# A change to a kernel

A Trainium2 kernel in Tile. Each change is traced through the code before it is run; then its result is given, and at the end why.

## The inputs

From the reference program:

~~~python
kernel_name = 'mk_xattn_ffn_d2_seqx_r4_0a30f8'
~~~

The reference program's inputs, by name, type and shape:

~~~text
x: float32 [16, 112, 256]
ctx_1024: float32 [16, 375, 256]
mask_BxS_bk1: bool [16, 112]
L0_xattn_Wq: float32 [256, 1024]
L0_xattn_Wk: float32 [256, 1024]
L0_xattn_Wv: float32 [256, 1024]
L0_xattn_Wo: float32 [1024, 256]
L0_xattn_bo: float32 [256]
L0_ffn_gate_w: float32 [2, 256]
L0_ffn_w1: float32 [2, 256, 1024]
L0_ffn_b1: float32 [2, 1024]
L0_ffn_w2: float32 [2, 1024, 256]
L0_ffn_b2: float32 [2, 256]
L0_ffn_sw1: float32 [256, 1024]
L0_ffn_sb1: float32 [1024]
L0_ffn_sw2: float32 [1024, 256]
L0_ffn_sb2: float32 [256]
L1_ffn_weight_int8: int8 [256, 256]
L1_ffn_weight_scale: float32 [256, 1]
L1_ffn_bias: float32 [256]
~~~

## The kernel

This version passes the check below.

~~~python
from contextlib import ExitStack
import concourse.bass as bass
import concourse.tile as tile
from concourse import bass_isa, mybir
from concourse._compat import with_exitstack
from concourse.masks import make_identity
F32 = mybir.dt.float32
I32 = mybir.dt.int32
BF16 = mybir.dt.bfloat16
I8 = mybir.dt.int8
U8 = mybir.dt.uint8
AF = mybir.ActivationFunctionType
ALU = mybir.AluOpType
AX = mybir.AxisListType
PSUM = bass.MemoryType.PSUM
P = 128
B, S, D = 16, 112, 256
SK = 375
KC, NKC = 125, 3
H, DH = 16, 64
INNER = H * DH
HID = 1024
DC = D // P
MC = INNER // P
FC = HID // P
GB = 2
NG = B // GB
GT = GB * S
EPS_LN = 1e-5
EPS_Q = 1e-5
NEG_BIG = 1e9
QSCALE = DH ** -0.5
ESCALE = D ** -0.5
ROUND = 1.5 * 2.0**23
UN = 4
UD = INNER // UN
WARM = 4
RSQRT_SEED = 0x5F3759DF
@with_exitstack
def tile_kernel(
    ctx: ExitStack,
    tc: tile.TileContext,
    x,
    ctx_in,
    mask_t,
    wq,
    wk,
    wv,
    wo,
    bo,
    gate_wt,
    w1,
    b1_t,
    w2,
    b2_t,
    sw1,
    sb1_t,
    sw2,
    sb2_t,
    wi8_t,
    wscale,
    bias,
    out,
):
    nc = tc.nc
    ctx.enter_context(tc.manual_schedule(engines={mybir.EngineType.PE}))
    wpool = ctx.enter_context(tc.tile_pool(name="weights", bufs=1))
    const = ctx.enter_context(tc.tile_pool(name="const", bufs=1))
    ctxp = ctx.enter_context(tc.tile_pool(name="ctx", bufs=6))
    tmp = ctx.enter_context(tc.tile_pool(name="tmp", bufs=2))
    small = ctx.enter_context(tc.tile_pool(name="small", bufs=4))
    first_att = ExitStack()
    awpool = first_att.enter_context(tc.tile_pool(name="att_weights", bufs=1))
    act = first_att.enter_context(tc.tile_pool(name="act", bufs=2))
    ps_sc = ctx.enter_context(tc.tile_pool(name="ps_sc", bufs=2, space=PSUM))
    ps_pp = ctx.enter_context(tc.tile_pool(name="ps_pp", bufs=1, space=PSUM))
    ps_pa = ctx.enter_context(tc.tile_pool(name="ps_pa", bufs=1, space=PSUM))
    ps_gen = ctx.enter_context(tc.tile_pool(name="ps_gen", bufs=2, space=PSUM))
    def gen(name):
        return ps_gen.tile([P, 512], F32, tag="gen", name=name)
    def turned(name):
        return ps_pp.tile([P, 512], F32, tag="pp", name=name)
    xall = const.tile([S, B, D], F32, tag="x", name="x")
    xs = [xall[:, b, :] for b in range(B)]
    ctx_nat = {}
    def load_ctx(b, again=False):
        t = ctxp.tile([KC, NKC, D], F32, tag="ctx_nat", name=f"ctx{b}_{int(again)}", bufs=3)
        nc.sync.dma_start(out=t, in_=ctx_in[b].rearrange("(c p) d -> p c d", p=KC))
        ctx_nat[b] = t
    def weight(src, name, dma, parts=1, pool=wpool):
        rows, cols = src.shape
        t = pool.tile([P, rows // P, cols], F32, tag=name, name=name)
        view = src.rearrange("(c p) n -> p c n", p=P)
        step = cols // parts
        for i in range(parts):
            sl = slice(i * step, (i + 1) * step)
            dma.dma_start(out=t[:, :, sl], in_=view[:, :, sl])
        return t
    t = ctxp.tile([KC, NKC, D], F32, tag="ctx_nat", name="ctx0_0", bufs=3)
    view = ctx_in[0].rearrange("(c p) d -> p c d", p=KC)
    nc.sync.dma_start(out=t[:S], in_=view[:S])
    nc.scalar.dma_start(out=xall[:, 0:2, :], in_=x[0:2].rearrange("b s d -> s b d"))
    nc.sync.dma_start(out=t[S:], in_=view[S:])
    ctx_nat[0] = t
    first_w = {
        n: awpool.tile([P, DC, INNER], F32, tag=n, name=n) for n in ("wk", "wq", "wv")
    }
    for k in range(UN):
        sl = slice(k * UD, (k + 1) * UD)
        for n, src, dma in (("wk", wk, nc.sync), ("wq", wq, nc.scalar), ("wv", wv, nc.sync)):
            dma.dma_start(
                out=first_w[n][:, :, sl], in_=src.rearrange("(c p) n -> p c n", p=P)[:, :, sl]
            )
        if k == 1:
            load_ctx(1)
    wk_sb, wq_sb, wv_sb = (first_w[n] for n in ("wk", "wq", "wv"))
    idle = tmp.tile([P, SK], F32, tag="e", name="idle", bufs=2)
    nc.vector.memset(idle, 0.0)
    pi = gen("pi")
    for _ in range(WARM):
        nc.tensor.matmul(pi[:, :SK], idle[:, :P], idle, start=True, stop=True)
    ident = const.tile([P, P], F32, tag="ident", name="ident")
    make_identity(nc, ident)
    ident16 = const.tile([P, P], BF16, tag="ident16", name="ident16")
    nc.vector.tensor_copy(ident16, ident)
    ones = const.tile([1, P], F32, tag="ones", name="ones")
    nc.vector.memset(ones, 1.0)
    def row_to_all(src, name):
        t = const.tile([S, D], F32, tag=name, name=name)
        nc.gpsimd.dma_start(out=t, in_=src.partition_broadcast(S))
        return t
    def small_const(src, name, dtype=F32):
        t = const.tile(list(src.shape), dtype, tag=name, name=name)
        nc.gpsimd.dma_start(out=t, in_=src)
        return t
    nc.sync.dma_start(out=xall[:, 2:4, :], in_=x[2:4].rearrange("b s d -> s b d"))
    bo_bc = row_to_all(bo, "bo")
    gw_sb = small_const(gate_wt, "gate")
    b1_sb = small_const(b1_t, "b1")
    sb1_sb = small_const(sb1_t, "sb1")
    b2_sb = small_const(b2_t, "b2")
    sb2_sb = small_const(sb2_t, "sb2")
    mask_sb = small_const(mask_t, "mask", I32)
    ws_bc = row_to_all(wscale, "wscale")
    bias_bc = row_to_all(bias, "bias")
    wi8_sb = tmp.tile([P, DC, D // 4], I32, tag="m1", name="wi8")
    nc.gpsimd.dma_start(out=wi8_sb, in_=wi8_t.rearrange("(c p) n -> p c n", p=P))
    wo_sb = weight(wo, "wo", nc.sync, 1, awpool)
    nc.sync.dma_start(out=xall[:, 4:, :], in_=x[4:].rearrange("b s d -> s b d"))
    sw1_sb = weight(sw1, "sw1", nc.sync)
    sw2_sb = weight(sw2, "sw2", nc.sync)
    w1_sb = [None, None]
    w2_sb = [None, None]
    for e in (1, 0):
        w1_sb[e] = weight(w1[e], f"w1_{e}", nc.sync)
        w2_sb[e] = weight(w2[e], f"w2_{e}", nc.sync)
    b2sum = const.tile([P, DC], F32, tag="b2sum", name="b2sum")
    nc.vector.tensor_tensor(b2sum, b2_sb[:, 0, :], b2_sb[:, 1, :], ALU.add)
    nc.vector.tensor_tensor(b2sum, b2sum, sb2_sb, ALU.add)
    negb = const.tile([S, B], F32, tag="negb", name="negb")
    nc.vector.tensor_scalar(negb, mask_sb.bitcast(U8), 1.0, NEG_BIG, ALU.subtract, ALU.mult)
    wi_sb = const.tile([P, DC, D], BF16, tag="wi", name="wi")
    nc.vector.tensor_copy(wi_sb, wi8_sb.bitcast(I8))
    def rsqrt(v, n, name):
        y = small.tile([S, n], F32, tag=f"rs_y{n}", name=f"y_{name}")
        t = small.tile([S, n], F32, tag=f"rs_t{n}", name=f"t_{name}")
        nc.vector.tensor_scalar(
            y.bitcast(I32), v.bitcast(I32), 1, None, ALU.logical_shift_right
        )
        nc.vector.tensor_scalar(
            y.bitcast(I32), y.bitcast(I32), -1.0, float(RSQRT_SEED), ALU.mult, ALU.add
        )
        for _ in range(3):
            nc.vector.tensor_tensor(t, y, y, ALU.mult)
            nc.vector.scalar_tensor_tensor(t, t, -0.5, v, ALU.mult, ALU.mult)
            nc.vector.scalar_tensor_tensor(y, t, 1.5, y, ALU.add, ALU.mult)
        return y
    def stats(bs, name):
        n = len(bs)
        mv = small.tile([S, n, 2], F32, tag=f"mv{n}", name=f"mv_{name}")
        for i, b in enumerate(bs):
            st = small.tile([S, 6], F32, tag="bn", name=f"bn_{name}_{i}")
            nc.vector.bn_stats(st, xs[b])
            nc.vector.bn_aggr(mv[:, i, :], st)
        v = small.tile([S, n], F32, tag=f"var{n}", name=f"var_{name}")
        nc.vector.tensor_scalar(v, mv[:, :, 1], EPS_LN, None, ALU.add)
        return mv, rsqrt(v, n, name)
    def normalize(b, mv, rstd, i, name):
        xn = tmp.tile([S, D], F32, tag="xn", name=f"xn_{name}_{b}", bufs=4)
        nc.vector.tensor_scalar(
            xn, xs[b], mv[:, i, 0:1], rstd[:, i : i + 1], ALU.subtract, ALU.mult
        )
        return xn
    def transposed(dst, src, name):
        pt = gen(f"pt_{name}")
        for c in range(DC):
            nc.tensor.transpose(
                pt[:, c * S : (c + 1) * S], src[:, c * P : (c + 1) * P], ident[:S, :S]
            )
        nc.scalar.copy(dst, pt[:, : DC * S].rearrange("p (c s) -> p c s", c=DC))
    ctxT, kT, vv, qT, xT0 = {}, {}, {}, {}, {}
    def ctxT_part(b, dc):
        if dc == 0:
            ctxT[b] = ctxp.tile([P, DC, SK], F32, tag="ctxT", name=f"ctxT{b}")
        pt = gen(f"pc_{b}_{dc}")
        for c in range(NKC):
            nc.tensor.transpose(
                pt[:, c * KC : (c + 1) * KC],
                ctx_nat[b][:, c, dc * P : (dc + 1) * P],
                ident[:KC, :KC],
            )
        nc.vector.tensor_copy(ctxT[b][:, dc, :], pt[:, :SK])
    def make_kT(b, m):
        pk = gen(f"pk_{b}_{m}")
        for dc in range(DC):
            nc.tensor.matmul(
                pk[:, :SK],
                wk_sb[:, dc, m * P : (m + 1) * P],
                ctxT[b][:, dc, :],
                start=(dc == 0),
                stop=(dc == DC - 1),
            )
        t = act.tile([P, SK], F32, tag="kT", name=f"kT_{b}_{m}", bufs=4)
        nc.scalar.copy(t, pk[:, :SK])
        kT[b, m] = t
    def make_v(b, k, cs):
        if cs[0] == 0:
            vv[b, k] = act.tile([KC, NKC, UD], F32, tag="v", name=f"v_{b}_{k}", bufs=2)
        pv = gen(f"pv_{b}_{k}_{cs[0]}")
        for n, c in enumerate(cs):
            for dc in range(DC):
                nc.tensor.matmul(
                    pv[:KC, n * UD : (n + 1) * UD],
                    ctxT[b][:, dc, c * KC : (c + 1) * KC],
                    wv_sb[:, dc, k * UD : (k + 1) * UD],
                    start=(dc == 0),
                    stop=(dc == DC - 1),
                )
        n = len(cs)
        nc.vector.tensor_copy(
            vv[b, k][:, cs[0] : cs[0] + n, :],
            pv[:KC, : n * UD].rearrange("p (c n) -> p c n", c=n),
        )
    norm0 = {}
    def q_norm(g):
        bs = range(g * GB, (g + 1) * GB)
        mv, rstd = stats(bs, f"l0_{g}")
        norm0[g] = [normalize(b, mv, rstd, i, "l0") for i, b in enumerate(bs)]
        for b in bs:
            nc.gpsimd.tensor_tensor(xs[b], xs[b], bo_bc, ALU.add)
    def q_turn(g, i):
        if i == 0:
            xT0[g] = act.tile([P, DC, GT], F32, tag="xT0", name=f"xT0_{g}", bufs=1)
        transposed(xT0[g][:, :, i * S : (i + 1) * S], norm0[g][i], f"x0_{g}_{i}")
    def make_q(g, m):
        pq = gen(f"pq_{g}_{m}")
        for dc in range(DC):
            nc.tensor.matmul(
                pq[:, :GT],
                wq_sb[:, dc, m * P : (m + 1) * P],
                xT0[g][:, dc, :],
                start=(dc == 0),
                stop=(dc == DC - 1),
            )
        t = act.tile([P, GT], F32, tag="qT", name=f"qT_{g}_{m}", bufs=MC + 2)
        if m % 2:
            nc.vector.tensor_scalar(t, pq[:, :GT], QSCALE, None, ALU.mult)
        else:
            nc.scalar.mul(t, pq[:, :GT], QSCALE)
        qT[g, m] = t
    probs, pTs, oT = {}, {}, {}
    def scores(u):
        b, k = divmod(u, UN)
        g, i = divmod(b, GB)
        tiles = []
        for j2 in range(2):
            m = 2 * k + j2
            sc = ps_sc.tile([P, 2, 512], F32, tag="sc", name=f"sc_{b}_{m}")
            for j in range(2):
                r = slice(j * DH, (j + 1) * DH)
                nc.tensor.matmul(
                    sc[:S, j, :SK],
                    qT[g, m][r, i * S : (i + 1) * S],
                    kT[b, m][r, :],
                    start=True,
                    stop=True,
                )
            tiles.append(sc)
        out_ps = []
        for j2, sc in enumerate(tiles):
            m = 2 * k + j2
            nmax = small.tile([S, 2], F32, tag="nmax", name=f"nmax_{b}_{m}")
            nc.vector.tensor_reduce(nmax, sc[:S, :, :SK], AX.X, ALU.max, negate=True)
            den = small.tile([S, 2], F32, tag="den", name=f"den_{b}_{m}")
            ps = []
            for j in range(2):
                p = act.tile([S, SK], F32, tag="p", name=f"p_{b}_{m}_{j}", bufs=6)
                nc.scalar.activation(
                    p, sc[:S, j, :SK], AF.Exp, bias=nmax[:, j : j + 1], accum_out=den[:, j : j + 1]
                )
                ps.append(p)
            rden = small.tile([S, 2], F32, tag="rden", name=f"rden_{b}_{m}")
            nc.vector.reciprocal(rden, den)
            for j in range(2):
                nc.gpsimd.tensor_scalar(ps[j], ps[j], rden[:, j : j + 1], None, ALU.mult)
            out_ps += ps
        probs[u] = out_ps
    def probs_T(p, name, on_act, pool, tag, bufs):
        pt = turned(f"pp_{name}")
        for c in range(NKC):
            nc.tensor.transpose(
                pt[:KC, c * S : (c + 1) * S], p[:, c * KC : (c + 1) * KC], ident[:S, :S]
            )
        t = pool.tile([KC, NKC * S], F32, tag=tag, name=f"pT_{name}", bufs=bufs)
        if on_act:
            nc.scalar.copy(t, pt[:KC, : NKC * S])
        else:
            nc.vector.tensor_copy(t, pt[:KC, : NKC * S])
        return t
    def unit_T(u, h):
        b, k = divmod(u, UN)
        pTs[u, h] = probs_T(probs[u][h], f"{b}_{k}_{h}", h % 2 == 0, act, "pT", 8)
    def weighted(u):
        b, k = divmod(u, UN)
        if k == 0:
            oT[b] = act.tile([P, MC, S], F32, tag="oT", name=f"oT_{b}")
        pa = ps_pa.tile([P, 512], F32, tag="pa", name=f"pa_{b}_{k}")
        for j2 in range(2):
            for c in range(NKC):
                for j in range(2):
                    h = 2 * j2 + j
                    nc.tensor.matmul(
                        pa[j * DH : (j + 1) * DH, j2 * S : (j2 + 1) * S],
                        vv[b, k][:, c, h * DH : (h + 1) * DH],
                        pTs[u, h][:, c * S : (c + 1) * S],
                        start=(c == 0),
                        stop=(c == NKC - 1),
                    )
        nc.vector.tensor_copy(
            oT[b][:, 2 * k : 2 * k + 2, :],
            pa[:, : 2 * S].rearrange("p (c s) -> p c s", c=2),
        )
    ffn_in, norm1 = {}, {}
    def attention_out(b):
        po = gen(f"po_{b}")
        for m in range(MC):
            nc.tensor.matmul(
                po[:S, :D], oT[b][:, m, :], wo_sb[:, m, :], start=(m == 0), stop=(m == MC - 1)
            )
        nc.vector.tensor_tensor(xs[b], po[:S, :D], xs[b], ALU.add)
        mv, rstd = stats([b], f"l1_{b}")
        norm1[b] = normalize(b, mv, rstd, 0, "l1")
    def ffn_turn(b):
        g, i = divmod(b, GB)
        if i == 0:
            ffn_in[g] = [
                tmp.tile([P, DC, GT], F32, tag=f"ffn_x{k}", name=f"ffn_x{k}_{g}") for k in range(2)
            ]
        xT, m1T = ffn_in[g]
        sl = slice(i * S, (i + 1) * S)
        xn = norm1[b]
        transposed(xT[:, :, sl], xn, f"x1_{b}")
    def gate(b):
        g, i = divmod(b, GB)
        xT, m1T = ffn_in[g]
        sl = slice(i * S, (i + 1) * S)
        xn = norm1[b]
        pg = gen(f"pg_{b}")
        for dc in range(DC):
            nc.tensor.matmul(
                pg[:S, :2], xT[:, dc, sl], gw_sb[:, dc, :], start=(dc == 0), stop=(dc == DC - 1)
            )
        gs = small.tile([S, 2], F32, tag="gs", name=f"gs_{b}")
        nc.vector.tensor_copy(gs, pg[:S, :2])
        second = small.tile([S, 1], F32, tag="second", name=f"second_{b}")
        nc.vector.tensor_tensor(second, gs[:, 1:2], gs[:, 0:1], ALU.is_gt)
        m1 = tmp.tile([S, D], F32, tag="m1", name=f"m1_{b}")
        nc.gpsimd.tensor_scalar(m1, xn, second, None, ALU.mult)
        norm1[b] = m1
    def ffn_turn_masked(b):
        g, i = divmod(b, GB)
        transposed(ffn_in[g][1][:, :, i * S : (i + 1) * S], norm1[b], f"m1_{b}")
    class Experts:
        def __init__(self, g):
            self.g, self.n, self.before = g, 0, None
            self.acc = None
            xT, m1T = ffn_in[g]
            self.steps = []
            for k, (src, wa, ba, wb) in enumerate(
                (
                    (xT, sw1_sb, sb1_sb, sw2_sb),
                    (m1T, w1_sb[1], b1_sb[:, 1, :], w2_sb[1]),
                    (xT, w1_sb[0], b1_sb[:, 0, :], w2_sb[0]),
                )
            ):
                self.steps += [(k, f, src, wa, ba, wb) for f in range(FC)]
        def second_layer(self, n, hT):
            _, f, _, _, _, wb = self.steps[n]
            for dc in range(DC):
                nc.tensor.matmul(
                    self.acc[:, dc, :GT],
                    wb[:, f, dc * P : (dc + 1) * P],
                    hT,
                    start=(n == 0),
                    stop=(n == len(self.steps) - 1),
                )
        def run(self, count):
            g = self.g
            if self.acc is None:
                self.acc = ps_sc.tile([P, 2, 512], F32, tag="sc", name=f"acc_{g}")
            for _ in range(count):
                n = self.n
                if n == len(self.steps):
                    return
                k, f, src, wa, ba, wb = self.steps[n]
                if k == 2 and f == 0:
                    xT, m1T = ffn_in[g]
                    nc.gpsimd.tensor_tensor(xT, xT, m1T, ALU.subtract)
                ph = gen(f"ph_{g}_{n}")
                for dc in range(DC):
                    nc.tensor.matmul(
                        ph[:, :GT],
                        wa[:, dc, f * P : (f + 1) * P],
                        src[:, dc, :],
                        start=(dc == 0),
                        stop=(dc == DC - 1),
                    )
                hT = tmp.tile([P, GT], F32, tag="hT", name=f"hT_{g}_{n}", bufs=3)
                if n % 2:
                    nc.vector.tensor_scalar(hT, ph[:, :GT], ba[:, f : f + 1], 0.0, ALU.add, ALU.max)
                else:
                    nc.scalar.activation(hT, ph[:, :GT], AF.Relu, bias=ba[:, f : f + 1])
                if self.before is not None:
                    self.second_layer(n - 1, self.before)
                self.before = hT
                self.n += 1
        def end(self):
            g = self.g
            self.second_layer(len(self.steps) - 1, self.before)
            yT = []
            for dc in range(DC):
                t = tmp.tile([P, GT], F32, tag="hT", name=f"yT_{g}_{dc}", bufs=3)
                nc.scalar.activation(t, self.acc[:, dc, :GT], AF.Identity, bias=b2sum[:, dc : dc + 1])
                yT.append(t)
            self.yT = yT
        def add(self):
            g, yT = self.g, self.yT
            for i in range(GB):
                b = g * GB + i
                py = gen(f"py_{b}")
                for dc in range(DC):
                    nc.tensor.transpose(
                        py[:S, dc * P : (dc + 1) * P], yT[dc][:, i * S : (i + 1) * S], ident
                    )
                nc.vector.tensor_tensor(xs[b], py[:S, :D], xs[b], ALU.add)
            mv, rstd = stats(range(g * GB, (g + 1) * GB), f"l2_{g}")
            for i in range(GB):
                norm2[g * GB + i] = normalize(g * GB + i, mv, rstd, i, "l2")
    norm2, xT2, es, rdens, aT = {}, {}, {}, {}, {}
    def second_1(b):
        xT2[b] = tmp.tile([P, DC, S], F32, tag="xT2", name=f"xT2_{b}")
        transposed(xT2[b], norm2[b], f"x2_{b}")
    def second_2(b):
        pe = gen(f"pe_{b}")
        for dc in range(DC):
            nc.tensor.matmul(
                pe[:S, :SK], xT2[b][:, dc, :], ctxT[b][:, dc, :], start=(dc == 0), stop=(dc == DC - 1)
            )
        e = tmp.tile([S, SK], F32, tag="e", name=f"e_{b}", bufs=2)
        nc.vector.tensor_scalar(e, pe[:S, :SK], ESCALE, negb[:, b : b + 1], ALU.mult, ALU.add)
        nmax = small.tile([S, 1], F32, tag="nmax2", name=f"nmax2_{b}")
        nc.vector.tensor_reduce(nmax, e, AX.X, ALU.max, negate=True)
        den = small.tile([S, 1], F32, tag="den2", name=f"den2_{b}")
        nc.scalar.activation(e, e, AF.Exp, bias=nmax, accum_out=den)
        rdens[b] = small.tile([S, 1], F32, tag="rden2", name=f"rden2_{b}")
        nc.vector.reciprocal(rdens[b], den)
        es[b] = e
    def second_3(b):
        aT[b] = probs_T(es[b], f"l2_{b}", b % 2 == 0, tmp, "aT", 2)
    def second_4(b):
        pa = gen(f"pa2_{b}")
        for c in range(NKC):
            nc.tensor.matmul(
                pa[:S, :D],
                aT[b][:, c * S : (c + 1) * S],
                ctx_nat[b][:, c, :],
                start=(c == 0),
                stop=(c == NKC - 1),
            )
        nc.vector.scalar_tensor_tensor(xs[b], pa[:S, :D], rdens[b], xs[b], ALU.mult, ALU.add)
    amax = const.tile([S, B], F32, tag="amax", name="amax")
    x3T = []
    def third(bs):
        mv, rstd = stats(bs, f"l3_{bs[0]}")
        for i, b in enumerate(bs):
            xn = normalize(b, mv, rstd, i, "l3")
            nc.vector.tensor_reduce(
                amax[:, b : b + 1], xn, AX.X, ALU.max, apply_absolute_value=True
            )
            nc.gpsimd.tensor_tensor(xs[b], xs[b], bias_bc, ALU.add)
            transposed(x3T[0][:, b, :, :], xn, f"x3_{b}")
    NU = B * UN
    extra = [[] for _ in range(NU + 8)]
    middle = [[] for _ in range(NU + 8)]
    def at(u, f, *a):
        extra[u].append((f, a))
    def mid(u, f, *a):
        middle[u].append((f, a))
    for b in range(B):
        u0 = b * UN
        if b + 1 < B:
            at(u0, ctxT_part, b + 1, 0)
            at(u0 + 1, ctxT_part, b + 1, 1)
        if b + 2 < B:
            at(u0 + 2, load_ctx, b + 2)
        at(u0 + UN + 1, attention_out, b)
        mid(u0 + UN + 2, ffn_turn, b)
        at(u0 + UN + 2, gate, b)
        mid(u0 + UN + 3, ffn_turn_masked, b)
    GU = GB * UN
    for g in range(NG - 1):
        at(g * GU, q_norm, g + 1)
        for i in range(GB):
            at(g * GU + 2 + i, q_turn, g + 1, i)
        for k in range(UN):
            for m in (2 * k, 2 * k + 1):
                at((g + 1) * GU - UN + k, make_q, g + 1, m)
    for k in range(1, UN):
        for m in (2 * k, 2 * k + 1):
            mid(k - 1, make_q, 0, m)
    experts = {}
    def block(g):
        experts[g] = Experts(g)
        experts[g].run(len(experts[g].steps))
        experts[g].end()
    def experts_add(g):
        experts[g].add()
    for g in range(NG - 2):
        u = (g + 1) * GU + UN - 1
        at(u, block, g)
        for i in range(GB):
            at(u, load_ctx, g * GB + i, True)
        mid(u + 1, experts_add, g)
        for i in range(GB):
            b = g * GB + i
            mid(u + 2 + i, second_1, b)
            at(u + 2 + i, second_2, b)
            mid(u + 3 + i, second_3, b)
            at(u + 3 + i, second_4, b)
    q_norm(0)
    for dc in range(DC):
        ctxT_part(0, dc)
    make_kT(0, 0)
    make_kT(0, 1)
    for i in range(GB):
        q_turn(0, i)
    for m in range(2):
        make_q(0, m)
    def unit(u, work=None):
        if u >= 2 and u - 2 < NU:
            weighted(u - 2)
        if u < NU:
            scores(u)
        nb, nk = divmod(u + 1, UN)
        vb, vk = divmod(u - 1, UN)
        has_k = u + 1 < NU
        has_p = 0 <= u - 1 < NU
        if has_p:
            unit_T(u - 1, 0)
        if has_k:
            make_kT(nb, 2 * nk)
        if has_p:
            unit_T(u - 1, 1)
            make_v(vb, vk, (0, 1))
        for f, a in middle[u]:
            f(*a)
        if work:
            work()
        if has_p:
            unit_T(u - 1, 2)
        if has_k:
            make_kT(nb, 2 * nk + 1)
        if has_p:
            unit_T(u - 1, 3)
            make_v(vb, vk, (2,))
        for f, a in extra[u]:
            f(*a)
    g6, g7 = NG - 2, NG - 1
    for i in range(GB):
        at(NU - 3, load_ctx, g6 * GB + i, True)
    for u in range(NU):
        unit(u)
    first = Experts(g6)
    for u in range(NU, NU + UN):
        unit(u, lambda: first.run(3))
        first.run(3)
    first.end()
    for i in range(GB):
        load_ctx(g7 * GB + i, True)
    first_att.close()
    fin = ctx.enter_context(tc.tile_pool(name="final", bufs=1))
    x3T.append(fin.tile([P, B, DC, S], F32, tag="x3T", name="x3T"))
    last = Experts(g7)
    b0 = g6 * GB
    early = list(range(0, B - 2 * GB))
    work = [
        lambda: third(early[0:4]),
        lambda: (third(early[4:8]), second_1(b0)),
        lambda: (second_2(b0), second_1(b0 + 1)),
        lambda: (second_2(b0 + 1), third(early[8:12])),
        lambda: (second_3(b0), second_3(b0 + 1)),
        lambda: (second_4(b0), second_4(b0 + 1)),
        lambda: third([b0, b0 + 1]),
    ]
    for n in range(8):
        last.run(3)
        if n == 0:
            first.add()
        if n < len(work):
            work[n]()
    last.end()
    last.add()
    b1 = g7 * GB
    for f in (second_1, second_2, second_3, second_4):
        for i in range(GB):
            f(b1 + i)
    third([b1, b1 + 1])
    amax1 = const.tile([S, 1], F32, tag="amax1", name="amax1")
    nc.vector.tensor_reduce(amax1, amax, AX.X, ALU.max)
    pm = gen("pm")
    nc.tensor.transpose(pm[:1, :S], amax1, ident[:S, :S])
    top = const.tile([1, 1], F32, tag="top", name="top")
    nc.vector.tensor_reduce(top, pm[:1, :S], AX.X, ALU.max)
    pb = gen("pb")
    nc.tensor.matmul(pb[:, :1], ones, top, start=True, stop=True)
    xscale = const.tile([P, 1], F32, tag="xscale", name="xscale")
    nc.vector.tensor_scalar(xscale, pb[:, :1], 1.0 / 127.0, EPS_Q, ALU.mult, ALU.max)
    rscale = const.tile([P, 1], F32, tag="rscale", name="rscale")
    nc.vector.reciprocal(rscale, xscale)
    wsx = fin.tile([S, 2, D], F32, tag="wsx", name="wsx")
    for j in range(2):
        nc.gpsimd.tensor_scalar(wsx[:, j, :], ws_bc, xscale[:S, :], None, ALU.mult)
    for pair in range(B // 2):
        t = x3T[0][:, 2 * pair : 2 * pair + 2, :, :]
        nc.vector.tensor_scalar(t, t, rscale, 127.0, ALU.mult, ALU.min)
        nc.vector.tensor_scalar(t, t, -128.0, ROUND, ALU.max, ALU.add)
        xi = fin.tile([P, 2, DC, S], BF16, tag="xi", name=f"xi_{pair}", bufs=3)
        nc.scalar.add(xi, t, -ROUND)
        pf = gen(f"pf_{pair}")
        for j in range(2):
            for c in range(DC):
                nc.tensor.matmul(
                    pf[:S, j * D : (j + 1) * D],
                    xi[:, j, c, :],
                    wi_sb[:, c, :],
                    start=(c == 0),
                    stop=(c == DC - 1),
                )
        y = fin.tile([S, 2, D], F32, tag="y", name=f"y_{pair}", bufs=3)
        nc.vector.tensor_tensor(
            y, pf[:S, : 2 * D].rearrange("p (j d) -> p j d", j=2), wsx, ALU.mult
        )
        nc.gpsimd.tensor_tensor(y, y, xall[:, 2 * pair : 2 * pair + 2, :], ALU.add)
        nc.sync.dma_start(
            out=out[2 * pair : 2 * pair + 2].rearrange("b s d -> s b d"), in_=y
        )
def kernel(**inputs):
    import numpy as np
    import concourse.bacc as bacc
    from concourse.bass_utils import run_bass_kernel_spmd
    def columns(a, lead):
        a = a.reshape(*lead, -1, P)
        return np.moveaxis(a, -1, 0)
    a = {k: np.asarray(v) for k, v in inputs.items()}
    laid = {
        "x": a["x"],
        "ctx": a["ctx_1024"],
        "mask_t": a["mask_BxS_bk1"].T,
        "wq": a["L0_xattn_Wq"],
        "wk": a["L0_xattn_Wk"],
        "wv": a["L0_xattn_Wv"],
        "wo": a["L0_xattn_Wo"],
        "bo": a["L0_xattn_bo"],
        "gate_wt": columns(a["L0_ffn_gate_w"], (2,)).transpose(0, 2, 1),
        "w1": a["L0_ffn_w1"],
        "b1_t": columns(a["L0_ffn_b1"], (2,)),
        "w2": a["L0_ffn_w2"],
        "b2_t": columns(a["L0_ffn_b2"], (2,)),
        "sw1": a["L0_ffn_sw1"],
        "sb1_t": columns(a["L0_ffn_sb1"], ()),
        "sw2": a["L0_ffn_sw2"],
        "sb2_t": columns(a["L0_ffn_sb2"], ()),
        "wi8_t": a["L1_ffn_weight_int8"].T,
        "wscale": a["L1_ffn_weight_scale"].reshape(-1),
        "bias": a["L1_ffn_bias"],
    }
    nc = bacc.Bacc("TRN2", target_bir_lowering=False, num_devices=1)
    arrays, args = {}, []
    for name, v in laid.items():
        v = np.ascontiguousarray(v)
        if v.dtype.itemsize == 1:
            v = v.view(np.int32)
        arrays[f"in_{name}"] = v
        args.append(
            nc.dram_tensor(f"in_{name}", v.shape, mybir.dt.from_np(v.dtype), kind="ExternalInput").ap()
        )
    out = nc.dram_tensor("out_0", (B, S, D), F32, kind="ExternalOutput").ap()
    with tile.TileContext(nc) as tc:
        tile_kernel(tc, *args, out)
    r = run_bass_kernel_spmd(nc, [arrays], core_ids=[0])
    return r.results[0]["out_0"]
~~~

## The check

Each version is built for the chip and then run in the instruction-level simulator with its race detector on. The run must end, and the outputs must be finite and agree with the reference within bounds. A version can fail by a data race, a semaphore race, a deadlock, NaN or inf, wrong values, a read of memory that it has not written, or a refusal by the build. The simulator fills memory that was never written with NaN and refuses most reads of bytes that still belong to an earlier tile. Tile gives a tile its slot at its first write; tiles of one tag take their slots in the order in which the code first writes them, while other ready work may be reordered; a deadlock over slots is found when the kernel is built.

## Change 1, to the kernel above

~~~diff
--- before.py
+++ after.py
@@ -63,7 +63,7 @@
     out,
 ):
     nc = tc.nc
-    ctx.enter_context(tc.manual_schedule(engines={mybir.EngineType.PE}))
+    ctx.enter_context(tc.manual_schedule())
     wpool = ctx.enter_context(tc.tile_pool(name="weights", bufs=1))
     const = ctx.enter_context(tc.tile_pool(name="const", bufs=1))
     ctxp = ctx.enter_context(tc.tile_pool(name="ctx", bufs=6))
@@ -98,10 +98,13 @@
         return t
     t = ctxp.tile([KC, NKC, D], F32, tag="ctx_nat", name="ctx0_0", bufs=3)
     view = ctx_in[0].rearrange("(c p) d -> p c d", p=KC)
-    nc.sync.dma_start(out=t[:S], in_=view[:S])
-    nc.scalar.dma_start(out=xall[:, 0:2, :], in_=x[0:2].rearrange("b s d -> s b d"))
+    nc.scalar.dma_start(out=t[:S], in_=view[:S])
+    nc.sync.dma_start(out=xall[:, 0:2, :], in_=x[0:2].rearrange("b s d -> s b d"))
     nc.sync.dma_start(out=t[S:], in_=view[S:])
     ctx_nat[0] = t
+    ones = const.tile([1, P], F32, tag="ones", name="ones")
+    nc.vector.memset(ones, 1.0)
+    nc.scalar.activation(ones[:, 0:1], ones[:, 1:2], AF.Identity)
     first_w = {
         n: awpool.tile([P, DC, INNER], F32, tag=n, name=n) for n in ("wk", "wq", "wv")
     }
@@ -114,6 +117,16 @@
         if k == 1:
             load_ctx(1)
     wk_sb, wq_sb, wv_sb = (first_w[n] for n in ("wk", "wq", "wv"))
+    nc.sync.dma_start(out=xall[:, 2:4, :], in_=x[2:4].rearrange("b s d -> s b d"))
+    wo_sb = weight(wo, "wo", nc.sync, 1, awpool)
+    nc.sync.dma_start(out=xall[:, 4:, :], in_=x[4:].rearrange("b s d -> s b d"))
+    sw1_sb = weight(sw1, "sw1", nc.sync)
+    sw2_sb = weight(sw2, "sw2", nc.sync)
+    w1_sb = [None, None]
+    w2_sb = [None, None]
+    for e in (1, 0):
+        w1_sb[e] = weight(w1[e], f"w1_{e}", nc.sync)
+        w2_sb[e] = weight(w2[e], f"w2_{e}", nc.sync)
     idle = tmp.tile([P, SK], F32, tag="e", name="idle", bufs=2)
     nc.vector.memset(idle, 0.0)
     pi = gen("pi")
@@ -121,10 +134,6 @@
         nc.tensor.matmul(pi[:, :SK], idle[:, :P], idle, start=True, stop=True)
     ident = const.tile([P, P], F32, tag="ident", name="ident")
     make_identity(nc, ident)
-    ident16 = const.tile([P, P], BF16, tag="ident16", name="ident16")
-    nc.vector.tensor_copy(ident16, ident)
-    ones = const.tile([1, P], F32, tag="ones", name="ones")
-    nc.vector.memset(ones, 1.0)
     def row_to_all(src, name):
         t = const.tile([S, D], F32, tag=name, name=name)
         nc.gpsimd.dma_start(out=t, in_=src.partition_broadcast(S))
@@ -133,7 +142,6 @@
         t = const.tile(list(src.shape), dtype, tag=name, name=name)
         nc.gpsimd.dma_start(out=t, in_=src)
         return t
-    nc.sync.dma_start(out=xall[:, 2:4, :], in_=x[2:4].rearrange("b s d -> s b d"))
     bo_bc = row_to_all(bo, "bo")
     gw_sb = small_const(gate_wt, "gate")
     b1_sb = small_const(b1_t, "b1")
@@ -145,22 +153,14 @@
     bias_bc = row_to_all(bias, "bias")
     wi8_sb = tmp.tile([P, DC, D // 4], I32, tag="m1", name="wi8")
     nc.gpsimd.dma_start(out=wi8_sb, in_=wi8_t.rearrange("(c p) n -> p c n", p=P))
-    wo_sb = weight(wo, "wo", nc.sync, 1, awpool)
-    nc.sync.dma_start(out=xall[:, 4:, :], in_=x[4:].rearrange("b s d -> s b d"))
-    sw1_sb = weight(sw1, "sw1", nc.sync)
-    sw2_sb = weight(sw2, "sw2", nc.sync)
-    w1_sb = [None, None]
-    w2_sb = [None, None]
-    for e in (1, 0):
-        w1_sb[e] = weight(w1[e], f"w1_{e}", nc.sync)
-        w2_sb[e] = weight(w2[e], f"w2_{e}", nc.sync)
     b2sum = const.tile([P, DC], F32, tag="b2sum", name="b2sum")
-    nc.vector.tensor_tensor(b2sum, b2_sb[:, 0, :], b2_sb[:, 1, :], ALU.add)
-    nc.vector.tensor_tensor(b2sum, b2sum, sb2_sb, ALU.add)
     negb = const.tile([S, B], F32, tag="negb", name="negb")
-    nc.vector.tensor_scalar(negb, mask_sb.bitcast(U8), 1.0, NEG_BIG, ALU.subtract, ALU.mult)
     wi_sb = const.tile([P, DC, D], BF16, tag="wi", name="wi")
-    nc.vector.tensor_copy(wi_sb, wi8_sb.bitcast(I8))
+    def late_constants():
+        nc.vector.tensor_tensor(b2sum, b2_sb[:, 0, :], b2_sb[:, 1, :], ALU.add)
+        nc.vector.tensor_tensor(b2sum, b2sum, sb2_sb, ALU.add)
+        nc.vector.tensor_scalar(negb, mask_sb.bitcast(U8), 1.0, NEG_BIG, ALU.subtract, ALU.mult)
+        nc.vector.tensor_copy(wi_sb, wi8_sb.bitcast(I8))
     def rsqrt(v, n, name):
         y = small.tile([S, n], F32, tag=f"rs_y{n}", name=f"y_{name}")
         t = small.tile([S, n], F32, tag=f"rs_t{n}", name=f"t_{name}")
@@ -170,9 +170,14 @@
         nc.vector.tensor_scalar(
             y.bitcast(I32), y.bitcast(I32), -1.0, float(RSQRT_SEED), ALU.mult, ALU.add
         )
+        w = small.tile([S, n], F32, tag=f"rs_w{n}", name=f"w_{name}")
+        nc.vector.tensor_scalar(w, v, -0.5, None, ALU.mult)
         for _ in range(3):
-            nc.vector.tensor_tensor(t, y, y, ALU.mult)
-            nc.vector.scalar_tensor_tensor(t, t, -0.5, v, ALU.mult, ALU.mult)
+            if n == 1:
+                nc.vector.scalar_tensor_tensor(t, y, w, y, ALU.mult, ALU.mult)
+            else:
+                nc.vector.tensor_tensor(t, y, y, ALU.mult)
+                nc.vector.tensor_tensor(t, t, w, ALU.mult)
             nc.vector.scalar_tensor_tensor(y, t, 1.5, y, ALU.add, ALU.mult)
         return y
     def stats(bs, name):
@@ -209,7 +214,10 @@
                 ctx_nat[b][:, c, dc * P : (dc + 1) * P],
                 ident[:KC, :KC],
             )
-        nc.vector.tensor_copy(ctxT[b][:, dc, :], pt[:, :SK])
+        if b == 0:
+            nc.scalar.copy(ctxT[b][:, dc, :], pt[:, :SK])
+        else:
+            nc.vector.tensor_copy(ctxT[b][:, dc, :], pt[:, :SK])
     def make_kT(b, m):
         pk = gen(f"pk_{b}_{m}")
         for dc in range(DC):
@@ -269,10 +277,10 @@
             nc.scalar.mul(t, pq[:, :GT], QSCALE)
         qT[g, m] = t
     probs, pTs, oT = {}, {}, {}
+    soft = {}
     def scores(u):
         b, k = divmod(u, UN)
         g, i = divmod(b, GB)
-        tiles = []
         for j2 in range(2):
             m = 2 * k + j2
             sc = ps_sc.tile([P, 2, 512], F32, tag="sc", name=f"sc_{b}_{m}")
@@ -285,26 +293,27 @@
                     start=True,
                     stop=True,
                 )
-            tiles.append(sc)
-        out_ps = []
-        for j2, sc in enumerate(tiles):
-            m = 2 * k + j2
             nmax = small.tile([S, 2], F32, tag="nmax", name=f"nmax_{b}_{m}")
             nc.vector.tensor_reduce(nmax, sc[:S, :, :SK], AX.X, ALU.max, negate=True)
-            den = small.tile([S, 2], F32, tag="den", name=f"den_{b}_{m}")
-            ps = []
-            for j in range(2):
-                p = act.tile([S, SK], F32, tag="p", name=f"p_{b}_{m}_{j}", bufs=6)
-                nc.scalar.activation(
-                    p, sc[:S, j, :SK], AF.Exp, bias=nmax[:, j : j + 1], accum_out=den[:, j : j + 1]
-                )
-                ps.append(p)
-            rden = small.tile([S, 2], F32, tag="rden", name=f"rden_{b}_{m}")
-            nc.vector.reciprocal(rden, den)
-            for j in range(2):
-                nc.gpsimd.tensor_scalar(ps[j], ps[j], rden[:, j : j + 1], None, ALU.mult)
-            out_ps += ps
-        probs[u] = out_ps
+            soft[u, j2] = (sc, nmax)
+        probs[u] = []
+    def exps(u, j2):
+        sc, nmax = soft.pop((u, j2))
+        den = small.tile([S, 2], F32, tag="den", name=f"den_{u}_{j2}")
+        for j in range(2):
+            p = act.tile([S, SK], F32, tag="p", name=f"p_{u}_{j2}_{j}", bufs=6)
+            nc.scalar.activation(
+                p, sc[:S, j, :SK], AF.Exp, bias=nmax[:, j : j + 1], accum_out=den[:, j : j + 1]
+            )
+            probs[u].append(p)
+        soft[u, j2] = den
+    def divide(u, j2):
+        den = soft.pop((u, j2))
+        rden = small.tile([S, 2], F32, tag="rden", name=f"rden_{u}_{j2}")
+        nc.vector.reciprocal(rden, den)
+        for j in range(2):
+            p = probs[u][2 * j2 + j]
+            nc.gpsimd.tensor_scalar(p, p, rden[:, j : j + 1], None, ALU.mult)
     def probs_T(p, name, on_act, pool, tag, bufs):
         pt = turned(f"pp_{name}")
         for c in range(NKC):
@@ -319,7 +328,7 @@
         return t
     def unit_T(u, h):
         b, k = divmod(u, UN)
-        pTs[u, h] = probs_T(probs[u][h], f"{b}_{k}_{h}", h % 2 == 0, act, "pT", 8)
+        pTs[u, h] = probs_T(probs[u][h], f"{b}_{k}_{h}", h >= 2, act, "pT", 8)
     def weighted(u):
         b, k = divmod(u, UN)
         if k == 0:
@@ -472,8 +481,7 @@
         nc.vector.tensor_reduce(nmax, e, AX.X, ALU.max, negate=True)
         den = small.tile([S, 1], F32, tag="den2", name=f"den2_{b}")
         nc.scalar.activation(e, e, AF.Exp, bias=nmax, accum_out=den)
-        rdens[b] = small.tile([S, 1], F32, tag="rden2", name=f"rden2_{b}")
-        nc.vector.reciprocal(rdens[b], den)
+        rdens[b] = den
         es[b] = e
     def second_3(b):
         aT[b] = probs_T(es[b], f"l2_{b}", b % 2 == 0, tmp, "aT", 2)
@@ -487,18 +495,20 @@
                 start=(c == 0),
                 stop=(c == NKC - 1),
             )
-        nc.vector.scalar_tensor_tensor(xs[b], pa[:S, :D], rdens[b], xs[b], ALU.mult, ALU.add)
+        rden = small.tile([S, 1], F32, tag="rden2", name=f"rden2_{b}")
+        nc.vector.reciprocal(rden, rdens[b])
+        nc.vector.scalar_tensor_tensor(xs[b], pa[:S, :D], rden, xs[b], ALU.mult, ALU.add)
     amax = const.tile([S, B], F32, tag="amax", name="amax")
     x3T = []
     def third(bs):
         mv, rstd = stats(bs, f"l3_{bs[0]}")
-        for i, b in enumerate(bs):
-            xn = normalize(b, mv, rstd, i, "l3")
+        rows = [normalize(b, mv, rstd, i, "l3") for i, b in enumerate(bs)]
+        for b, xn in zip(bs, rows):
+            transposed(x3T[0][:, b, :, :], xn, f"x3_{b}")
             nc.vector.tensor_reduce(
                 amax[:, b : b + 1], xn, AX.X, ALU.max, apply_absolute_value=True
             )
             nc.gpsimd.tensor_tensor(xs[b], xs[b], bias_bc, ALU.add)
-            transposed(x3T[0][:, b, :, :], xn, f"x3_{b}")
     NU = B * UN
     extra = [[] for _ in range(NU + 8)]
     middle = [[] for _ in range(NU + 8)]
@@ -519,15 +529,16 @@
         mid(u0 + UN + 3, ffn_turn_masked, b)
     GU = GB * UN
     for g in range(NG - 1):
-        at(g * GU, q_norm, g + 1)
+        at(g * GU + 2, q_norm, g + 1)
         for i in range(GB):
-            at(g * GU + 2 + i, q_turn, g + 1, i)
+            mid(g * GU + 4, q_turn, g + 1, i)
         for k in range(UN):
             for m in (2 * k, 2 * k + 1):
                 at((g + 1) * GU - UN + k, make_q, g + 1, m)
     for k in range(1, UN):
         for m in (2 * k, 2 * k + 1):
             mid(k - 1, make_q, 0, m)
+    at(1, late_constants)
     experts = {}
     def block(g):
         experts[g] = Experts(g)
@@ -556,35 +567,50 @@
         q_turn(0, i)
     for m in range(2):
         make_q(0, m)
+    blocks = {(g + 1) * GU + UN - 1 for g in range(NG - 2)}
     def unit(u, work=None):
-        if u >= 2 and u - 2 < NU:
-            weighted(u - 2)
-        if u < NU:
-            scores(u)
         nb, nk = divmod(u + 1, UN)
         vb, vk = divmod(u - 1, UN)
+        has_s = u < NU
         has_k = u + 1 < NU
         has_p = 0 <= u - 1 < NU
+        has_w = u >= 2 and u - 2 < NU
+        after_block = u - 1 in blocks
+        if has_w and after_block:
+            weighted(u - 2)
+        if has_s:
+            scores(u)
+            exps(u, 0)
+        if has_w and not after_block:
+            weighted(u - 2)
+        if has_k:
+            make_kT(nb, 2 * nk)
+        if has_s:
+            exps(u, 1)
         if has_p:
             unit_T(u - 1, 0)
-        if has_k:
-            make_kT(nb, 2 * nk)
+        if has_s:
+            divide(u, 0)
         if has_p:
+            make_v(vb, vk, (0, 1))
             unit_T(u - 1, 1)
-            make_v(vb, vk, (0, 1))
+        if has_s:
+            divide(u, 1)
         for f, a in middle[u]:
             f(*a)
         if work:
             work()
-        if has_p:
-            unit_T(u - 1, 2)
         if has_k:
             make_kT(nb, 2 * nk + 1)
         if has_p:
+            unit_T(u - 1, 2)
+            make_v(vb, vk, (2,))
+        if has_p and u in blocks:
             unit_T(u - 1, 3)
-            make_v(vb, vk, (2,))
         for f, a in extra[u]:
             f(*a)
+        if has_p and u not in blocks:
+            unit_T(u - 1, 3)
     g6, g7 = NG - 2, NG - 1
     for i in range(GB):
         at(NU - 3, load_ctx, g6 * GB + i, True)
@@ -640,7 +666,8 @@
     wsx = fin.tile([S, 2, D], F32, tag="wsx", name="wsx")
     for j in range(2):
         nc.gpsimd.tensor_scalar(wsx[:, j, :], ws_bc, xscale[:S, :], None, ALU.mult)
-    for pair in range(B // 2):
+    pfs = {}
+    def quantized(pair):
         t = x3T[0][:, 2 * pair : 2 * pair + 2, :, :]
         nc.vector.tensor_scalar(t, t, rscale, 127.0, ALU.mult, ALU.min)
         nc.vector.tensor_scalar(t, t, -128.0, ROUND, ALU.max, ALU.add)
@@ -656,14 +683,21 @@
                     start=(c == 0),
                     stop=(c == DC - 1),
                 )
+        pfs[pair] = pf
+    def stored(pair):
         y = fin.tile([S, 2, D], F32, tag="y", name=f"y_{pair}", bufs=3)
         nc.vector.tensor_tensor(
-            y, pf[:S, : 2 * D].rearrange("p (j d) -> p j d", j=2), wsx, ALU.mult
+            y, pfs[pair][:S, : 2 * D].rearrange("p (j d) -> p j d", j=2), wsx, ALU.mult
         )
         nc.gpsimd.tensor_tensor(y, y, xall[:, 2 * pair : 2 * pair + 2, :], ALU.add)
         nc.sync.dma_start(
             out=out[2 * pair : 2 * pair + 2].rearrange("b s d -> s b d"), in_=y
         )
+    for pair in range(B // 2 + 1):
+        if pair < B // 2:
+            quantized(pair)
+        if pair > 0:
+            stored(pair - 1)
 def kernel(**inputs):
     import numpy as np
     import concourse.bacc as bacc
~~~

### Trace

**1. Hunks in order.**
- `manual_schedule()` loses its engine set, which was only PE.
- The first x and ctx0 DMAs swap queues. `ones` moves up and gains a one-element `Identity` activation.
- Weight and x DMAs move ahead of `idle`. `ident16` goes. The constant arithmetic moves into `late_constants` at `extra[1]`.
- `rsqrt` gains `w` (tag `rs_w{n}`). ctxT(0) is evacuated by ScalarE.
- `scores` splits into `scores`, `exps` and `divide` (tags `sc`, `nmax`, `den`, `p`, `rden`). `unit_T` uses ScalarE for h >= 2.
- The reciprocal of `den2` moves into `second_4`.
- `third` normalizes all rows first (tag `xn`), then transposes and reduces.
- `q_norm` moves to extra 8g+2, and both `q_turn` calls to mid 8g+4.
- The order inside `unit` changes.
- The closing loop splits into `quantized` and `stored`, one pair apart.

**2. Start-up reads.** `ones[:, 0:1]` is written with Identity of `ones[:, 1:2]`, which the preceding memset set to 1.0, so the row stays all ones for the `pb` matmul. `ident16` has no remaining reader. `wi8` sits in tag `m1`, two slots; it is read at `extra[1]`, and the first `gate` comes at u=6. `negb` is first read at u=13, `b2sum` in the block at u=11, `wi_sb` in the tail. Each has its writer in `late_constants`, which closes these moved reads.

**3. rsqrt.** w = -0.5·v. With n == 1, `scalar_tensor_tensor(t, y, w, y, mult, mult)` gives -0.5·v·y², with `w` a legal [S,1] operand. With n = 2 or 4, two `tensor_tensor` calls give the same product. The values agree with the old formula.

**4. PSUM.** `ps_sc` is 2 tiles × 2 banks, plus pp 1, pa 1, gen 2: 8 banks. In unit u both `sc` tiles are last read by `exps(u, 0)` and `exps(u, 1)`, before `extra[u]` allocates `acc`. `acc` is read out by `end()` before `scores(u+1)` is traced. No extra bank is needed.

**5. Tag `p`, bufs=6.** In unit 1, p of unit 0 holds four slots and `exps(1, 0)` takes two. `exps(1, 1)` then asks for two more ahead of `unit_T(0, 0)` in the code. Does that lock?
- ScalarE waits for `unit_T(0, 0)`'s transposes on PE. Those need pp (evacuated earlier) and p already divided; PE's preceding `make_kT` is evacuated by ScalarE before `exps(1, 1)`.
- The second wait is for `unit_T(0, 1)`. Before it come the DVE copy for h=0, `divide(1, 0)` (needing only `exps(1, 0)`) and `make_v` (DVE copy).
- No ScalarE instruction lies between on that path. With per-engine order the wait resolves, and the same holds in middle units and at u=63.

**6. Moved q work.** `xT0` has one slot. xT0[g+1] is first written at mid 8g+4. The last reads of xT0[g] are at extra 8g-1, or mid 2 for g=0. `make_q(g+1)` reads from extra 8g+4, after the write.

**7. Tag `xn`, main loop, bufs=4.** `q_norm` takes two at extra 8g+2, where the odd batch's `gate` was registered earlier and has finished with its row. They end at mid 8g+4, where `q_turn` is registered ahead of `experts_add`; that takes two, ending at mid 8g+13 and 8g+14 (residues 5 and 6). `attention_out` takes one at residues 5 and 1. The count stays within 4.

**8. Tag `hT`, bufs=3, tail.** `first.end()` leaves two yT live. `last.run(3)` writes hT_0 into the third slot, and hT_1 on DVE needs one more. hT_0 is freed by PE's `second_layer(0, hT_0)`, which follows ph_1 on PE and needs only hT_0, `acc` and weights. hT_2 on ScalarE then waits for `second_layer(1)`, which follows ph_2 on PE. Each wait resolves, and `first.add()` runs after.

**9. Tag `xn` in the tail.** At n=0 the calls are `last.run(3)`, `first.add()`, then `work[0]` = `third(early[0:4])`.
- `first.add()` ends with `norm2[g * GB + i] = normalize(...)`, so norm2[12] and norm2[13] hold two of the four slots. Their only readers are the transposes of `second_1(12)` in `work[1]` and `second_1(13)` in `work[2]`.
- norm1[15] no longer holds a slot: `gate(15)` at extra 66 was its last reader.
- `rows = [normalize(b, mv, rstd, i, "l3") ...]` now issues four `tensor_scalar` writes in a row on DVE. Rows 0 and 1 take the remaining two slots. Row 2 needs a fifth.

**10. Can a slot come free for row 2?**
- Row 0 and row 1 each have two readers: PE's `transposed` and DVE's `tensor_reduce` into `amax`. The reduces come after all four normalizes in code order. With DVE held to code order they sit behind the blocked row 2 write, so neither slot can be released.
- norm2[12] is released by `second_1(12)`. On PE its transposes come behind those of rows 2 and 3, and behind `third(early[4:8])`. PE waits on row 2, which DVE has not written.
- norm2[13] is later still.

Every release of a slot is downstream of the write that needs it: a closed cycle.

**11. Why the earlier version escapes.** The old loop normalized, reduced and transposed one row at a time. Row 0's reduce preceded row 2's normalize, so two slots were enough. DVE was also outside the manual set, so ready work could pass a blocked write. Both escapes are removed here. The body of `manual_schedule` is not printed; the bare call replacing an explicit PE set is read as covering all engines.

**12. Remaining places.** `den2` has four slots and lives from `second_2` to `second_4`. In the closing loop `pf` for pair and pair-1 are the two live `gen` tiles; pair+1 comes after `stored(pair-1)` has read its tile. `xi` and `y` have three slots each. These close.

**13. Weighing.** The `xn` cycle involves only fixed counts (2 + 4 rows against 4 slots) and code order on DVE and PE, so no timing avoids it. A slot deadlock is found at build, before any value is computed. No other place examined gives a fault. The forecast is a deadlock at `third(early[0:4])`; the main doubt is whether the bare call really fixes DVE's order.

Verdict before the run: it deadlocks (chance of passing: 6 in 100).

### Result

The version deadlocked.

~~~text
DeadlockException: Deadlock detected!
Tile ctx15_1_9147 (needed by I-9148, InstDMACopy from kernel.py::88) is waiting for a slot of tag 'ctx_nat' of pool 'ctx' (bufs=3); all of that tag's slots are held by ctx12_1_8667, ctx13_1_8669, ctx14_1_9145.
Tile xn_l3_2_9245 (needed by I-9246, InstTensorScalarPtr from kernel.py::195) is waiting for a slot of tag 'xn' of pool 'tmp' (bufs=4); all of that tag's slots are held by xn_l2_12_9207, xn_l2_13_9209, xn_l3_0_9241, xn_l3_1_9243.
If the tiles on a line above must be live at the same time, raise bufs= for their tag or give some of them another tag.
  line 742, in kernel: with tile.TileContext(nc) as tc:
~~~

## Trying a fix

Steps 9 and 10 found this fault: the `xn` line shows `xn_l2_12`, `xn_l2_13`, `xn_l3_0` and `xn_l3_1` filling bufs=4 while `xn_l3_2` waits. The `ctx15_1` line follows from it, since `second_4(12)` must free `ctx12_1`. Pairwise rows fit the two free slots.

~~~diff
--- before.py
+++ after.py
@@ -503,11 +503,13 @@
     def third(bs):
         mv, rstd = stats(bs, f"l3_{bs[0]}")
-        rows = [normalize(b, mv, rstd, i, "l3") for i, b in enumerate(bs)]
-        for b, xn in zip(bs, rows):
-            transposed(x3T[0][:, b, :, :], xn, f"x3_{b}")
-            nc.vector.tensor_reduce(
-                amax[:, b : b + 1], xn, AX.X, ALU.max, apply_absolute_value=True
-            )
-            nc.gpsimd.tensor_tensor(xs[b], xs[b], bias_bc, ALU.add)
+        for j in range(0, len(bs), 2):
+            pair = bs[j : j + 2]
+            rows = [normalize(b, mv, rstd, j + i, "l3") for i, b in enumerate(pair)]
+            for b, xn in zip(pair, rows):
+                transposed(x3T[0][:, b, :, :], xn, f"x3_{b}")
+                nc.vector.tensor_reduce(
+                    amax[:, b : b + 1], xn, AX.X, ALU.max, apply_absolute_value=True
+                )
+                nc.gpsimd.tensor_tensor(xs[b], xs[b], bias_bc, ALU.add)
     NU = B * UN
     extra = [[] for _ in range(NU + 8)]
~~~

Row 0's transposes and reduce now precede row 2's normalize in code, so its slot comes free without any later work; the same holds for rows 1 and 3, and for `early[4:8]`. `ctx15_1` then gets its slot after `second_4(12)`. No tile or space is added, and the arithmetic is unchanged. The remaining risk is a later fault in the tail that the deadlock hid, since the build had not reached it; the counts there close. Chance of passing: 87 in 100.

The patched version passed the check.

The run confirms that two rows at a time fit tag `xn` and that no second fault was hidden: tags `p` and `hT` pass at bufs=6 and bufs=3. The patched version was not run on a chip. The patch cures the fault. It gives up part of the change: in a batch of four, rows 2 and 3 are no longer normalized before the transposes of rows 0 and 1. `q_norm` and `add` normalize two rows and need no mending.

## Why change 1 failed

The rule is slot arithmetic from the code: a batch of writes in one tag, plus the tiles of that tag still live, must fit bufs unless a release can come before the blocked write. Here 2 + 4 rows met 4 slots; the repair makes it 2 + 2. The earlier kernel reduced and transposed each row before the next, with only PE in the manual set. That the bare `manual_schedule()` holds VectorE to code order is likely.

On a chip. The build stops while the instructions are being ordered, so no program exists and nothing reaches a chip.

The trace in hindsight. Steps 9 and 10 decided it, and both hold. Step 11 rested on a reading of the bare `manual_schedule()` as covering all engines; the result fits that reading without printing the body. No step examined the wait on `ctx_nat`, which follows from the `xn` cycle. Steps 5 and 8, on tags `p` and `hT`, are borne out: the patched version leaves both tags as they were and passes.

To carry over. When a loop that writes and consumes one tile at a time is split into write-all then consume-all, add the tiles of that tag still live from earlier code to the batch and compare with bufs, taking the consumers that follow the blocked write on an engine held to code order as stuck behind it.
